# A change to a kernel

A Trainium2 kernel in raw Bass. Each change is traced through the code before it is run; then its result is given, and at the end why.

## The inputs

From the reference program:

~~~python
kernel_name = 'mk_lm_tower_d2_tok_ids512_r4_0eac89'
~~~

The reference program's inputs, by name, type and shape:

~~~text
x: int32 [8, 1024]
L0_tok_bin_embeddings: float32 [51, 128]
L0_tok_w1: float32 [1, 128]
L0_tok_b1: float32 [128]
L0_tok_w2: float32 [128, 128]
L0_tok_b2: float32 [128]
L0_attn_ln1_g: float32 [128]
L0_attn_ln1_b: float32 [128]
L0_attn_ln2_g: float32 [128]
L0_attn_ln2_b: float32 [128]
L0_attn_time_decay: float32 [128]
L0_attn_tm_q: float32 [1, 1, 128]
L0_attn_tm_k: float32 [1, 1, 128]
L0_attn_tm_v: float32 [1, 1, 128]
L0_attn_tm_g: float32 [1, 1, 128]
L0_attn_Wq: float32 [128, 128]
L0_attn_Wk: float32 [128, 128]
L0_attn_Wv: float32 [128, 128]
L0_attn_Wg: float32 [128, 128]
L0_attn_Wo: float32 [128, 128]
L0_attn_rms_scale: float32 [128]
L0_attn_W1: float32 [512, 128]
L0_attn_W2: float32 [128, 512]
L0_ffn_Wr: float32 [128, 8]
L0_ffn_W1: float32 [8, 128, 512]
L0_ffn_b1: float32 [8, 512]
L0_ffn_W2: float32 [8, 512, 128]
L0_ffn_b2: float32 [8, 128]
L1_attn_Lambda_re: float32 [128, 64]
L1_attn_Lambda_im: float32 [128, 64]
L1_attn_P: float32 [128, 64, 2]
L1_attn_B: float32 [128, 64, 2]
L1_attn_C: float32 [128, 64, 2]
L1_attn_D: float32 [128]
L1_attn_log_step: float32 [128]
L1_ffn_gate_w: float32 [4, 128]
L1_ffn_thr_w: float32 [1, 128]
L1_ffn_fc1_w: float32 [4, 128, 128]
L1_ffn_lora_A: float32 [4, 128, 16]
L1_ffn_lora_B: float32 [4, 16, 128]
L1_ffn_fc2_w: float32 [4, 128, 128]
~~~

## The kernel

This version passes the check below. Parts that the changes do not touch are left out, as marked.

~~~python
import numpy as np
import concourse.bass as bass
from concourse import mybir
from contextlib import ExitStack
F32 = mybir.dt.float32
I32 = mybir.dt.int32
U32 = mybir.dt.uint32
ALU = mybir.AluOpType
ACT = mybir.ActivationFunctionType
AX = mybir.AxisListType
P = 128
BATCH, SEQ, D = 8, 1024, 128
# ... lines 13 to 28 left out
    def __init__(self, nc, ctx, tag, banks=None):
        self.nc, self.ctx, self.tag, self.banks, self.used, self.sems = nc, ctx, tag, banks, 0, []
# ... lines 31 to 34 left out
        bank = self.banks[:, self.used, 0:int(np.prod(shape[1:]))]
# ... lines 36 to 58 left out
def after(eng, sem, n):
    if not (isinstance(n, int) and n <= 0):
# ... lines 61 to 161 left out
def embed_tokens(nc, w, k, H, stats):
    with ExitStack() as ctx:
# ... lines 164 to 192 left out
        with nc.Block() as block:
# ... lines 194 to 242 left out
            def _(act):
# ... lines 244 to 258 left out
                for g, u, first, last, lead in pairs(act, NG):
                    if isinstance(g, int) and g == NG // 4 - 1:
# ... lines 261 to 273 left out
            def _(dve):
# ... lines 275 to 310 left out
                for g, u, first, last, lead in pairs(dve, NG):
# ... lines 312 to 314 left out
                    if not isinstance(g, int) or g >= 4:
# ... lines 316 to 321 left out
    k["banks"] = m.ctx.enter_context(nc.psum_tensor("banks", [P, 8, HALF], F32))
# ... lines 323 to 379 left out
def attention(nc, w, k, H, X2, mean, rstd, stats):
    with ExitStack() as ctx:
# ... lines 382 to 415 left out
        S = {n: m.sem(n) for n in (
            "in lam ready shift xn res turned hs diff mix proj projc xvc ss ssv root rms rb qn exp "
            "v vT g vc01 vc23 vc4 kt u Zs rzb nearp nearc vsb vTsb gsb vcsb ktsb qk kend kc qc qin near1 near23 um state rz rg "
            "scoreA scoreB maskA maskB maskC av att wo x2 dveM dveO dveC dveF").split()}
# ... lines 420 to 426 left out
        with nc.Block() as block:
# ... lines 428 to 565 left out
            def _(pe):
# ... lines 567 to 609 left out
                def operands(b, first, last):
# ... lines 611 to 616 left out
                    for name, b0, Wn, x_ in (("vT", 6, "Wv", 2), ("g", 0, "Wg", 3)):
                        if name == "vT":
                            pe.wait_ge(S["qn"], 4 * b + 4)
                        elif not first:
# ... lines 621 to 693 left out
                def core(b, first, last):
                    pe.wait_ge(S["kc"], b + 1)
                    pe.wait_ge(S["qc"], b + 1)
                    for k_ in range(KS):
                        if k_ % 2:
                            pe.wait_ge(S["maskC"], KS // 2 * b + k_ // 2 + 1)
                        for name, hs_ in (("A", (0, 1)), ("B", (2, 3))):
                            if k_ and k_ % 2 == 0:
                                pe.wait_ge(S["mask" + name], KS // 2 * b + k_ // 2)
                            elif k_ == 0 and name == "B":
                                pe.wait_ge(S["um"], b + 1)
                            elif k_ == 0 and not last:
# ... lines 706 to 1093 left out
def moe_select(nc, w, k, rows, rt, ssm, HX, LM):
    with ExitStack() as ctx:
# ... lines 1096 to 1098 left out
        sqr, guess, R = ([LM[:, j, u, :] for u in range(4)] for j in range(3))
# ... lines 1100 to 1118 left out
        s_S, s_Sc = ([m.sem(f"{n}{u}") for u in range(4)] for n in ("S", "Sc"))
# ... lines 1120 to 1124 left out
        with nc.Block() as block:
# ... lines 1126 to 1171 left out
            def _(act):
# ... lines 1173 to 1179 left out
                for i in passes(act, ITERS):
                    first = isinstance(i, int)
                    st = Steps(act, s_act2, i, 4)
                    for v in range(2):
# ... lines 1184 to 1197 left out
                        elif v == 0:
# ... lines 1199 to 1700 left out
NF = 8
COMPLEX = range(2, NF)
# ... lines 1703 to 1710 left out
def ssm_tables():
# ... lines 1712 to 1723 left out
    for c in range(NF):
# ... lines 1725 to 1744 left out
def matrix_at():
    at, n = {}, 0
    for c in range(NF):
# ... lines 1748 to 1945 left out
def ssm_spectrum(nc, b, Kt, odd, waves, fwds, KA, KB, dc, m, Y, pc, pd, pz, done):
    Drow, alt, PQ, p512 = (b[n] for n in ("Drow", "alt", "PQ", "p512"))
    at, NM = matrix_at()
    fwd = lambda n: fwds[:, n, :]
    spectrum_part = lambda c, part: pz[2 * part + c // 4][:, P * (c % 4):P * (c % 4) + P]
    s_pe, s_dve, s_kf, s_f, s_ka = (m.sem(n) for n in ("spe", "sdve", "kf", "f", "ka"))
    def on_pe(pe):
        pe.wait_ge(done["waves"], 32)
        for v in range(2):
            for t in range(4):
                c = slice(P * t, P * t + P)
                dst = (pc, pd)[v][:, c]
                for q in (2 * v, 2 * v + 1):
                    nc.tensor.matmul(dst, waves[:, 0, q, c], PQ[:, q, 0, :], start=(q == 2 * v), stop=False, skip_group_check=True)
                    ins = nc.tensor.matmul(dst, waves[:, 1, q, c], PQ[:, q, 1, :], start=False, stop=(q == 3), skip_group_check=True)
                if v == 0:
                    nc.tensor.matmul(dst, alt[:, :], p512[:, :], start=False, stop=True, skip_group_check=True)
        ins.then_inc(s_pe, 1)
        pe.wait_ge(done["fwd"], 16)
        pe.wait_ge(s_kf, 1)
        for c in range(NF):
            ins = forward_parts(nc, at, fwd, Y, c, lambda p_: spectrum_part(c, p_), 1)
        ins.then_inc(s_f, 1)
    def on_act(act):
        act.wait_ge(s_f, 1)
        for c in range(NF):
            for j in range(2 if c else 1):
                ins = nc.scalar.copy(KA[:, c, j, :], spectrum_part(c, 0))
        ins.then_inc(s_ka, 1)
    def fold(dve):
        st = Steps(dve, s_dve)
        st.link(nc.vector.memset(dc[:, :], 1.0))
        st.link(nc.vector.memset(dc[0:1, :], 0.0))
        dve.wait_ge(s_pe, 1)
        st.link(nc.vector.tensor_copy(odd, pd[:, :]))
        TT = nc.vector.tensor_tensor
        TT(Kt[:, 0:4, :].rearrange("p a b -> p (a b)"), pc[:, :], odd, ALU.add)
        st.link(TT(Kt[:, 4:8, :].rearrange("p a b -> p (a b)"), pc[:, :], odd, ALU.subtract))
        st.link(TT(Kt[0:1, 0, :], Kt[0:1, 0, :], Drow[:, :], ALU.add))
        split_rows(nc, Y, lambda j: Kt[:, 2 * j:2 * j + 2, :].rearrange("p a b -> p (a b)"), 1, st).then_inc(s_kf, 1)
        return st
    def keep(dve, st):
        dve.wait_ge(s_f, 1)
        nc.vector.tensor_scalar(KB[:, 0, :], spectrum_part(0, 1), dc[:, 0:1], None, ALU.mult)
        for c in range(1, NF):
            nc.vector.tensor_copy(KB[:, c, :], spectrum_part(c, 1))
        dve.wait_ge(s_ka, 1)
        st.link(nc.vector.tensor_scalar(KA[:, 0, 1, :], KA[:, 0, 0, :], dc[:, 0:1], None, ALU.mult))
        st.link(nc.vector.tensor_copy(KA[0:1, 0, 1, :], spectrum_part(0, 1)[0:1, :]))
    return on_pe, on_act, fold, keep
def ssm_convolve(nc, w, k, H, X2, mean, rstd, KA, KB, stats, fwds, load_next, next_loads):
    with ExitStack() as ctx:
        m = Mem(nc, ctx, "sc", k["banks"])
        at, NM = matrix_at()
        inv = m.sb("inv", [P, NM, P])
        fwd = lambda n: fwds[:, n, :]
        NB = 2
        W_ = NB * P
        xu = m.sb("xu", [P, 4, 2, NB, P])
        Y = {n: m.sb(n, [P, 2 * W_]) for n in FOLDS}
        T1 = [m.sb(f"T1{u}", [P, 2, NB, P]) for u in range(2)]
        T2 = [m.sb(f"T2{u}", [P, 2, NB, P]) for u in range(2)]
        YF = m.sb("YF", [P, NF, 2, W_])
        wide_of = lambda j: X2[:, 4 * j:4 * j + 4, :].rearrange("p a b -> p (a b)")
        Z = [wide_of(j) for j in range(8)]
        F = [wide_of(8 + j) if j < 2 else m.sb(f"F{j}", [P, 2 * W_])[:, :] for j in range(8)]
        pf = [m.ps() for j in range(4)]
        pz = [m.ps() for j in range(4)]
        s_inv, s_xu, s_next = m.sem("inv"), m.sem("xu"), m.sem("next")
        s_dve2 = m.sem("dve2")
        s_y, s_tile, s_used, s_z, s_zc, s_h, s_prod, s_dve3 = (m.sem(n) for n in ("y", "tile", "used", "z", "zc", "h", "prod", "dve3"))
        TT, MUL, ADD, SUB = nc.vector.tensor_tensor, ALU.mult, ALU.add, ALU.subtract
        STT = nc.vector.scalar_tensor_tensor
        results = [((0,), 0), ((1,), 0), ((2, 3), 0), ((2, 3), 1), ((4, 5), 0), ((4, 5), 1), ((6, 7), 0), ((6, 7), 1)]
        split = lambda x, nb, st: split_rows(nc, Y, x, nb, st)
        forward = lambda c, dst, nb: forward_parts(nc, at, fwd, Y, c, dst, nb)
        with nc.Block() as block:
            @block.sync
            def _(sp):
                sp.dma_start(inv[:, :, :], w["c_inv"]).then_inc(s_inv, 16)
                load_next(sp, s_next)
                sp.wait_ge(s_inv, 16)
                sp.wait_ge(s_next, next_loads)
# ... lines 2029 to 2039 stand in the diff
                            for c in cs_:
                                for src, mat in (((0, 0), (1, 1)), ((0, 2), (1, 0)))[kind]:
                                    ins = nc.tensor.matmul(pz[j % 4][:, W_ * h:W_ * h + W_], inv[:, at[c, h] + mat, :], YF[:, c, src, :],
                                                           start=(n == 0), stop=(n == 2 * len(cs_) - 1), skip_group_check=True)
                                    n += 1
                        ins.then_inc(s_z, 1)
                def spectrum(i):
                    pe.wait_ge(s_y, i + 1)
                    for c in range(NF):
                        if c >= 4:
                            pe.wait_ge(s_used, NF * i + c - 3)
                        elif not isinstance(i, int):
                            pe.wait_ge(s_used, NF * (i - 1) + c + 5)
                        forward(c, lambda p_: pf[c % 4][:, W_ * p_:W_ * p_ + W_], NB).then_inc(s_tile, 1)
                spectrum(0)
                pe.wait_ge(s_inv, 16)
                for i in passes(pe, BATCH // NB - 1):
                    back(i)
                    spectrum(i + 1)
                back(BATCH // NB - 1)
            @block.scalar
            def _(act):
                for i in passes(act, BATCH // NB):
                    if not isinstance(i, int):
                        act.wait_ge(s_h, i)
                    for j in range(8):
                        act.wait_ge(s_z, 8 * i + j + 1)
                        nc.scalar.copy(Z[j][:, :], pz[j % 4][:, :]).then_inc(s_zc, 1)
            @block.gpsimd
            def _(pool):
                for i in passes(pool, BATCH // NB):
                    for c in range(NF):
                        pool.wait_ge(s_used, NF * i + c + 1)
                        u = c % 2
                        o = lambda p_: YF[:, c, p_, :].rearrange("p (b h) -> p b h", b=NB)
                        nc.gpsimd.tensor_tensor(o(0), T1[u][:, 0], T2[u][:, 1], SUB)
                        nc.gpsimd.tensor_tensor(o(1), T1[u][:, 1], T2[u][:, 0], ADD).then_inc(s_prod, 1)
            @block.vector
            def _(dve):
                def inputs_of(i):
                    s2 = Steps(dve, s_dve2, i, 1)
                    normalise(i)
                    dve.wait_ge(s_xu, i + 1)
                    split(lambda j: xu[:, j].rearrange("p w b h -> p (w b h)"), NB, s2).then_inc(s_y, 1)
                    s2.close()
                def normalise(i):
                    for b in range(NB):
                        for t in range(TILES):
                            n = (i * NB + b) * TILES + t
                            ins = nc.vector.tensor_scalar(xu[:, t // 2, t % 2, b, :], H[:, n, :], mean[:, bass.ds(n, 1)], rstd[:, bass.ds(n, 1)], SUB, MUL)
                    ins.then_inc(s_xu, 1)
                inputs_of(0)
                def products(i, c):
                    dve.wait_ge(s_tile, NF * i + c + 1)
                    if c >= 2:
                        dve.wait_ge(s_prod, NF * i + c - 1)
                    elif not isinstance(i, int):
                        dve.wait_ge(s_prod, NF * (i - 1) + c + 7)
                    u = c % 2
                    src = pf[c % 4][:, :].rearrange("p (c b h) -> p c b h", c=2, b=NB)
                    TT(T1[u][:, :, :, :], src, KA[:, c, :, :].unsqueeze(2).broadcast_to([P, 2, NB, P]), MUL)
                    TT(T2[u][:, :, :, :], src, KB[:, c, :].unsqueeze(1).unsqueeze(1).broadcast_to([P, 2, NB, P]), MUL).then_inc(s_used, 1)
                def outputs(i, part, s3):
                    z0, z4, r1, i1, r2, i2, r3, i3 = (z[:, :] for z in Z)
                    sA, dA, sr, dr, si, di, y2, y6 = (x[:, :] for x in F)
                    have = lambda n: dve.wait_ge(s_zc, 8 * i + n)
                    if part == 0:
                        have(2)
                        TT(sA, z0, z4, ADD)
                        s3.link(TT(dA, z0, z4, SUB))
                    if part == 1:
                        have(5)
                        TT(z0, sA, r2, ADD)
                        TT(z4, sA, r2, SUB)
                    if part == 2:
                        have(6)
                        TT(y2, dA, i2, SUB)
                        TT(y6, dA, i2, ADD)
                        have(7)
                        TT(sr, r1, r3, ADD)
# ... lines 2120 to 2143 left out
                for c in range(NF):
                    products(0, c)
                for i in passes(dve, BATCH // NB - 1):
                    s3 = Steps(dve, s_dve3, i, 5)
                    inputs_of(i + 1)
                    for c in range(NF):
# ... lines 2150 to 2153 left out
                for c in range(NF):
# ... lines 2155 to 2201 left out
def kernel(**inputs):
# ... lines 2203 to 2208 left out
    for name, a in {**inputs, **tables()}.items():
        a = _np.ascontiguousarray(a)
        arrays[f"in_{name}"] = a
        args[name] = nc.dram_tensor(f"in_{name}", a.shape, _mybir.dt.from_np(a.dtype), kind="ExternalInput").ap()
    out = nc.dram_tensor("out_0", (BATCH, SEQ, D), F32, kind="ExternalOutput").ap()
# ... lines 2214 to 2216 left out
~~~

## The check

Each version is built for the chip and then run in the instruction-level simulator with its race detector on. The run must end, and the outputs must be finite and agree with the reference within bounds. A version can fail by a data race, a semaphore race, a deadlock, NaN or inf, wrong values, a read of memory that it has not written, or a refusal by the build. The simulator fills memory that was never written with NaN and refuses most reads of bytes that still belong to an earlier tile.

## Change 1, to the kernel above

~~~diff
--- before.py
+++ after.py
@@ -2029,11 +2029,12 @@
             @block.tensor
             def _(pe):
                 def back(i):
-                    pe.wait_ge(s_prod, NF * i + NF)
                     for j, (cs_, kind) in enumerate(results):
+                        if kind == 0:
+                            pe.wait_ge(s_prod, NF * i + max(cs_) + 1)
                         if j >= 4:
                             pe.wait_ge(s_zc, 8 * i + j - 3)
-                        elif not isinstance(i, int):
+                        elif not isinstance(i, int) or i:
                             pe.wait_ge(s_zc, 8 * (i - 1) + j + 5)
                         for h in range(2):
                             n = 0
~~~

### Trace

1. The diff has one hunk, in `back(i)` on PE.
   - The single `pe.wait_ge(s_prod, NF * i + NF)` at the head goes.
   - Each `kind == 0` entry of `results` gains `pe.wait_ge(s_prod, NF * i + max(cs_) + 1)`.
   - The `elif` guarding j < 4 becomes `not isinstance(i, int) or i`, so an integer i above 0 also waits on `s_zc`.
   - Touched: semaphores `s_prod` and `s_zc`, reads of `YF`, and writes of `pz[0..3]`. No shape or buffer changes.

2. Does each YF slice exist before its matmul? `results` runs (0,), (1,), (2,3) kind 0, (2,3) kind 1, (4,5) twice, (6,7) twice. For i=0 the waits are 1, 2, 4, none, 6, none, 8, none. Pool raises `s_prod` once per c in order, on the `o(1)` instruction, so 4 means c=0..3 are written. The `kind == 1` entries follow the `kind == 0` entry with the same `cs_` on the same PE queue. For i=2 the waits are 17, 18, 20, 22, 24; for i=3 they are 25, 26, 28, 30, 32, and 32 is the final total.
   - `o(0)` carries no increment. Each Q7 core finishes its share of one instruction before starting the next, as the Trainium skill's GPSIMD Engine Reference says, so completion of `o(1)` on all cores covers `o(0)`. Reads of YF are ordered.

3. Can Pool overwrite YF for trip i+1 while `back(i)` still reads it? Pool waits `s_used >= NF*(i+1)+c+1`. That comes from `products(i+1, c)`, which waits `s_tile >= NF*(i+1)+c+1`. That increment sits on a `spectrum(i+1)` matmul, issued after all of `back(i)`. The Trainium skill's TensorE page says matmuls start and complete in program order, so the read is over.

4. What did the removed head wait protect besides YF? First candidate: `pz[j]` for j < 4 against ScalarE copies of the previous trip.
   - i=0: there is no earlier user in this block and no wait is taken.
   - i as a loop value, say 2: j=0..3 wait `s_zc` at 13..16, meaning copies j=4..7 of trip 1 have completed, exactly the last readers of `pz[0..3]`.
   - i=3, from `back(BATCH // NB - 1)`, is an integer. The old `elif` skipped it and leaned on `s_prod` 32. At 25 that support is weaker, but `or i` is true, so j=0..3 wait 21..24. If `passes` gave integers above 0, the same clause would cover them.
   - j >= 4 waits `8 * i + j - 3`, the copy of j-4 on the same bank. Banks `pz` are protected on every trip.

5. Second candidate: `spectrum(i+1)` when i is integer 0. Then i+1 is integer 1 and c < 4 takes no `s_used` wait before overwriting `pf[c % 4]`. The old cover was `s_prod` >= 8. In the new code j=6 of `back(0)` waits `NF * 0 + 7 + 1 = 8`, ahead of `spectrum(1)` on the same queue. Pool reaches 8 only after `s_used` 8, so every DVE read of `pf` is done.

6. Third candidate: `products(1, c)` with integer 1 skips the `s_prod` wait for c < 2 before rewriting `T1[u]`, `T2[u]`. It waits `s_tile` >= 9, posted by `spectrum(1)` after that same wait of 8 in `back(0)`. Pool's reads are finished. This also holds.

7. Does earlier PE work collide with something new? DVE may now read `pf` while PE writes `pz`. Both are separate `m.ps()` allocations, with `bank = self.banks[:, self.used, ...]` taking one bank per index; the update of `used` is left out. Each holds 512 fp32 columns, a full bank.

8. Could the waits form a cycle? Take `back(3)` at j=4: it needs `s_zc` 25, so ScalarE must pass `s_h` >= 3, from DVE output work of earlier trips. That work needs `s_zc` up to 24, fed by `back(2)`, and products(3, c), fed by `spectrum(3)`; both precede `back(3)` on PE. Pool needs only `s_used`. No edge leads back into `back(3)`. The lines placing the `s_h` increment are left out; ScalarE's wait on it is unchanged and still gates overwriting `Z`.

9. Semaphore ordering: `s_prod` rises only on Pool and `s_zc` only on ScalarE, one increment at a time, so each lower threshold names one definite increment. The wait operands keep the form already used, `NF * i` plus a constant.

10. Weighing: no fault was found. The riskiest new access is the `back(3)` write of `pz[0..3]` before all products of trip 3 exist; `elif not isinstance(i, int) or i:` closes it, and the final wait of `NF * i + 8` keeps the implicit cover for `spectrum(i + 1)`. The forecast is a pass.

Verdict before the run: it passes the check (chance of passing: 91 in 100).

### Result

The version passed the check. It also gave the right result on a Trainium2 chip.

## Why change 1 passed

A near version failed with a data race:

~~~text
PsumBankConflict: PSUM bank conflict (core 0): PE WRITE(banks) and the earlier Activation READ(banks) both use PSUM bank 7, partitions 0-31, and nothing orders them: the earlier instruction is Activation instruction #1045 and engine PE is only synchronized with Activation instructions through #1044.
Prior Instruction I-7905 : ACT TensorCopy wait:S[sc_z]>=R[Activation_tmp_7902] out=[dt.float32@all_HX_set+11776:[[16384, 128], [1, 512]]] in=[dt.float32@banks_set+3584:[[4096, 128], [1, 512]]]  update:S[sc_zc]++1
[cut]
~~~

From that version to this one:

~~~diff
--- before.py
+++ after.py
@@ -2035,5 +2035,5 @@
                         if j >= 4:
                             pe.wait_ge(s_zc, 8 * i + j - 3)
-                        elif not isinstance(i, int):
+                        elif not isinstance(i, int) or i:
                             pe.wait_ge(s_zc, 8 * (i - 1) + j + 5)
                         for h in range(2):
~~~

The change lets `back(i)` start once the first products exist instead of all eight. The old head wait for `NF * i + NF` also carried an order that no line stated: on the last, integer trip `back(3)`, `pz[0..3]` may be rewritten only after ScalarE's trip-2 copies of j=4..7.

With the finer waits, j=2 asks for `s_prod` 28 and j=3 adds none. So `elif not isinstance(i, int) or i:` must supply the order itself: for i=3 it waits `s_zc` 21..24, exactly those copies.

The near version lacks `or i`, so `back(3)` takes no `s_zc` wait for j below 4. Its message names a ScalarE read at `banks_set+3584`, which is 7 × 512, bank 7, and says PE was synchronized only through #1044, one short of #1045. The pair is likely the trip-2 copy for j=7 and the j=3 matmul into `pz[3]`.

The rule, that accesses by two engines to one PSUM bank and quadrant must be ordered, comes from the message and the PSUM page. In the passing kernel before the change, `s_prod` 32 likely covered that copy through DVE's output waits; the interleaving is left out.

The trace in hindsight. The forecast was right, and for the right cause. Step 4 decided it: it saw that the integer trip i=3 had leaned on `s_prod` 32, that 25 is weaker, and that `or i` restores waits of 21..24. The near version's bank 7 conflict confirms this reading.

The counts 17, 18, 20, 22, 24 in step 2, 13..16 and 21..24 in step 4, and 25 in step 8 recount correctly.

Step 7 rested on the left-out update of `used`, and step 8 on the left-out `s_h` increment. The pass settles step 8's doubt about a cycle. The offset 3584 fits eight consecutive banks, with `pz[3]` as bank 7.

To carry over. When one late wait is split into earlier, finer ones, list every buffer reuse the late wait ordered indirectly, and check peeled integer trips, where an `isinstance` guard may skip the explicit wait.
